# A change to a kernel

A Trainium2 kernel in Tile for eight cores. Each change is traced through the code before it is run; then its result is given, and at the end why.

## The inputs

From the reference program:

~~~python
kernel_name = 'mk_recurrent_d1_jaxref_r8_ba447c'
~~~

The reference program's inputs, by name, type and shape, before any split over the cores:

~~~text
L0_attn_x: bfloat16 [4, 1024, 128]
L0_attn_w_qkv: bfloat16 [128, 384]
L0_attn_b_qkv: bfloat16 [384]
L0_attn_w_out: bfloat16 [128, 128]
L0_attn_b_out: bfloat16 [128]
L0_ffn_gate_w: bfloat16 [16, 128]
L0_ffn_gate_bias: bfloat16 [16]
L0_ffn_Wg: bfloat16 [16, 64, 128]
L0_ffn_Wu: bfloat16 [16, 64, 128]
L0_ffn_Wd: bfloat16 [16, 128, 64]
L0_ffn_Ws_g: bfloat16 [128, 128]
L0_ffn_Ws_u: bfloat16 [128, 128]
L0_ffn_Ws_d: bfloat16 [128, 128]
~~~

## The kernel

This version passes the check below.

~~~python
from concourse import mybir, bass
BF = mybir.dt.bfloat16
F = mybir.dt.float32
I32 = mybir.dt.int32
AF = mybir.ActivationFunctionType
OP = mybir.AluOpType
AX = mybir.AxisListType
E = mybir.EngineType
NEG = -1.0e30
SCALE = 8 ** -0.5
BOUND = 60.0
def input_shard_spec():
    return {"L0_attn_x": (("core_a", "core_b"), None, None)}
def kernel(tc, ins, outs):
    nc = tc.nc
    with (
        tc.sbuf_pool(name="sb", bufs=1) as sb,
        tc.sbuf_pool(name="wk", bufs=3) as wk,
        tc.psum_pool(name="ps", bufs=1) as ps,
    ):
        with tc.manual_schedule():
            build(tc, nc, ins, outs[0], sb, wk, ps)
def build(tc, nc, ins, out, sb, wk, ps):
    V, S, G, T = nc.vector, nc.scalar, nc.gpsimd, nc.tensor
    def U(name, dt=F):
        return ps.tile([128, 2, 512 if dt is F else 1024], dt, name=name, tag="u", bufs=2)
    def P1(name, shape=(128, 512), dt=F):
        return ps.tile(list(shape), dt, name=name, tag="s", bufs=3)
    def mm(o, l, r, st, sp=True):
        return T.matmul(o, lhsT=l, rhs=r, start=st, stop=sp, skip_group_check=True)
    x = ins["L0_attn_x"]
    xs = sb.tile([128, 8, 128], BF, name="xs")
    xv = x[0].rearrange("(s p) d -> p s d", p=128)
    nc.sync.dma_start(out=xs[:, 0:2, :], in_=xv[:, 0:2, :])
    nc.scalar.dma_start(out=xs[:, 2:5, :], in_=xv[:, 2:5, :])
    nc.sync.dma_start(out=xs[:, 5:8, :], in_=xv[:, 5:8, :])
    S.preload_act_table_set("natural_log_exp_and_others")
    wqkv = sb.tile([128, 384], BF, name="wqkv")
    nc.scalar.dma_start(out=wqkv[:], in_=ins["L0_attn_w_qkv"][:, :])
    brow = sb.tile([1, 384], BF, name="brow")
    nc.sync.dma_start(out=brow[:], in_=ins["L0_attn_b_qkv"].rearrange("(o n) -> o n", o=1))
    gw = sb.tile([16, 128], BF, name="gw")
    nc.scalar.dma_start(out=gw[:], in_=ins["L0_ffn_gate_w"][:, :])
    wd = sb.tile([128, 16, 64], BF, name="wd")
    nc.sync.dma_start(out=wd[:], in_=ins["L0_ffn_Wd"].rearrange("e h i -> h e i"))
    wuN = sb.tile([128, 1, 1024], BF, name="wuN")
    nc.sync.dma_start_transpose(out=wuN[:], in_=ins["L0_ffn_Wu"].rearrange("e i h -> (e i) h"))
    wsT = [sb.tile([128, 1, 128], BF, name=f"wsT{i}") for i in range(3)]
    for i, k in ((1, "L0_ffn_Ws_u"), (0, "L0_ffn_Ws_g"), (2, "L0_ffn_Ws_d")):
        nc.sync.dma_start_transpose(out=wsT[i][:], in_=ins[k][:, :])
    wgN = sb.tile([128, 1, 1024], BF, name="wgN")
    nc.sync.dma_start_transpose(out=wgN[:], in_=ins["L0_ffn_Wg"].rearrange("e i h -> (e i) h"))
    gb = sb.tile([128, 16], BF, name="gb")
    nc.sync.dma_start(out=gb[:], in_=ins["L0_ffn_gate_bias"].rearrange("(o n) -> o n", o=1).to_broadcast([128, 16]))
    wo = sb.tile([128, 128], BF, name="wo")
    nc.sync.dma_start(out=wo[0:96, :], in_=ins["L0_attn_w_out"][32:128, :])
    nc.sync.dma_start(out=wo[96:128, :], in_=ins["L0_attn_w_out"][0:32, :])
    bo = sb.tile([1, 128], BF, name="bo")
    nc.sync.dma_start(out=bo[:], in_=ins["L0_attn_b_out"].rearrange("(o n) -> o n", o=1))
    par_sp = nc.sync.snap(nc.sync.partition_id() % 2)
    xo = sb.tile([128, 2, 256], BF, name="xo")
    for c in range(2):
        for jj in range(2):
            nc.sync.dma_start(out=xo[64 * jj : 64 * jj + 64, c, :].rearrange("t (e d) -> t e d", e=2),
                              in_=x[0, bass.ds(par_sp * 128 + 512 * c + 256 * jj, 128)].rearrange("(t e) d -> t e d", e=2))
    fill = sb.tile([128, 512], BF, name="fill")
    V.memset(fill[:], 0.0)
    ones = sb.tile([1, 128], BF, name="ones")
    V.memset(ones[:], 1.0)
    qG = [sb.tile([128, 512], BF, name=f"qG{a}") for a in range(4)]
    for a in range(4):
        V.memset(qG[a][:], 0.0)
    eps = sb.tile([128, 1], F, name="eps")
    V.memset(eps[:], 1e-5)
    par_v = nc.vector.snap(nc.vector.partition_id() % 2)
    vG = sb.tile([128, 8, 4, 9], BF, name="vG")
    V.memset(vG[:, :, :, 8:9], 1.0)
    vL = sb.tile([128, 8, 4, 25], BF, name="vL")
    V.memset(vL[:, :, :, 24:25], 1.0)
    gs8 = sb.tile([128, 4, 8], F, name="gs8")
    V.memset(gs8[:], NEG)
    idn = sb.tile([128, 128], BF, name="idn")
    G.memset(idn[:], 0.0)
    G.affine_select(out=idn[:], in_=idn[:], compare_op=OP.not_equal, fill=1.0, base=0, pattern=[[-1, 128]], channel_multiplier=1)
    xnT = sb.tile([128, 9 * 128], BF, name="xnT")
    G.memset(xnT[:, 0:128], 0.0)
    prow = sb.tile([1, 2, 4, 32], BF, name="prow")
    G.memset(prow[:], 0.0)
    c2 = sb.tile([1, 2], BF, name="c2")
    G.memset(c2[:, 0:1], NEG)
    G.memset(c2[:, 1:2], 0.0)
    for t, row in ((1, 27), (0, 9)):
        V.tensor_copy(prow[:, t, :, row : row + 1], c2[:, bass.ds(par_v, 1)].unsqueeze(1).to_broadcast([1, 4, 1]))
    wqk = sb.tile([128, 4, 4, 32], BF, name="wqk")
    G.memset(wqk[:], 0.0)
    bqk = sb.tile([1, 4, 4, 32], BF, name="bqk")
    G.memset(bqk[:], 0.0)
    G.memset(bqk[:, 0, :, 9:10], 1.0)
    G.memset(bqk[:, 1, :, 8:9], 1.0)
    G.memset(bqk[:, 2, :, 27:28], 1.0)
    G.memset(bqk[:, 3, :, 24:27], 1.0)
    wq, wk_, wv_ = wqkv[:, 0:128], wqkv[:, 128:256], wqkv[:, 256:384]
    bq, bk, bv = brow[:, 0:128], brow[:, 128:256], brow[:, 256:384]
    rm4 = sb.tile([128, 3, 4], F, name="rm4")
    G.memset(rm4[:], 1.0)
    G.affine_select(out=rm4[:], in_=rm4[:], compare_op=OP.is_ge, fill=0.0, base=0, pattern=[[-8, 3], [-32, 4]], channel_multiplier=1)
    G.affine_select(out=rm4[:], in_=rm4[:], compare_op=OP.is_ge, fill=0.0, base=7, pattern=[[8, 3], [32, 4]], channel_multiplier=-1)
    G.affine_select(out=rm4[:], in_=rm4[:], compare_op=OP.not_equal, fill=1.0, base=-24, pattern=[[-1, 3], [-32, 4]], channel_multiplier=1)
    G.affine_select(out=rm4[:], in_=rm4[:], compare_op=OP.not_equal, fill=1.0, base=-27, pattern=[[0, 3], [-32, 4]], channel_multiplier=1)
    rmask = sb.tile([128, 3], F, name="rmask")
    for i, src in ((1, wk_), (0, wq)):
        G.tensor_copy(wqk[:, 2 + i, :, 0:24], src[:, 32:128].rearrange("p (a d) -> p a d", a=4))
        G.tensor_copy(wqk[:, i, :, 0:8], src[:, 0:32].rearrange("p (a d) -> p a d", a=4))
    for i, src in ((0, bq), (1, bk)):
        G.tensor_copy(bqk[:, i, :, 0:8], src[:, 0:32].rearrange("p (a d) -> p a d", a=4))
        G.tensor_copy(bqk[:, 2 + i, :, 0:24], src[:, 32:128].rearrange("p (a d) -> p a d", a=4))
    w4 = wqk[:].rearrange("p t a c -> p t (a c)")
    b4 = bqk[:].rearrange("p t a c -> p t (a c)")
    pr = prow[:].rearrange("p t a c -> p t (a c)")
    maskL = sb.tile([128, 32], BF, name="maskL")
    G.memset(maskL[:], 0.0)
    for h in range(2):
        sl = maskL[64 * h : 64 * h + 64, :]
        G.affine_select(out=sl, in_=sl, compare_op=OP.is_ge, fill=NEG, base=0, pattern=[[-1, 32]], channel_multiplier=1)
        G.affine_select(out=sl, in_=sl, compare_op=OP.is_ge, fill=NEG, base=32, pattern=[[1, 32]], channel_multiplier=-1)
    maskM = sb.tile([128, 32], BF, name="maskM")
    G.tensor_scalar(maskM[:], maskL[:], 0.0, 3.0e38, OP.is_ge, OP.mult)
    hblk = sb.tile([128, 16], F, name="hblk")
    G.memset(hblk[:], 1.0)
    G.affine_select(out=hblk[:], in_=hblk[:], compare_op=OP.is_ge, fill=0.0, base=0, pattern=[[-8, 16]], channel_multiplier=1)
    G.affine_select(out=hblk[:], in_=hblk[:], compare_op=OP.is_ge, fill=0.0, base=7, pattern=[[8, 16]], channel_multiplier=-1)
    maskD = sb.tile([128, 128], BF, name="maskD")
    G.memset(maskD[:], 0.0)
    G.affine_select(out=maskD[:], in_=maskD[:], compare_op=OP.is_ge, fill=NEG, base=0, pattern=[[1, 128]], channel_multiplier=-1)
    r3 = sb.tile([96, 3], F, name="r3")
    G.memset(r3[:], 1.0)
    G.affine_select(out=r3[:], in_=r3[:], compare_op=OP.is_ge, fill=0.0, base=0, pattern=[[-32, 3]], channel_multiplier=1)
    G.affine_select(out=r3[:], in_=r3[:], compare_op=OP.is_ge, fill=0.0, base=31, pattern=[[32, 3]], channel_multiplier=-1)
    i3 = sb.tile([96, 32], BF, name="i3")
    G.tensor_tensor(i3[:], idn[0:96, 0:32], idn[0:96, 32:64], OP.add)
    G.tensor_tensor(i3[:], i3[:], idn[0:96, 64:96], OP.add)
    pg = ps.tile([128, 512], F, name="pg", tag="w", bufs=1)
    mm(pg[:], fill[:, 0:128], fill[:], True, False)
    def warm(n, cols=368):
        for i in range(n):
            mm(pg[:, 144 : 144 + cols], fill[:, 0:128], fill[:, 0:cols], False)
    warm(75, 70)
    bst = sb.tile([128, 8, 6], F, name="bst")
    mv = sb.tile([128, 8, 2], F, name="mv")
    lnv = sb.tile([128, 8], F, name="lnv")
    rstd = sb.tile([128, 8], F, name="rstd")
    nmr = sb.tile([128, 8], F, name="nmr")
    xn = sb.tile([128, 8, 128], BF, name="xn")
    tp = [P1(f"tp{h}", (128, 544), BF) for h in range(2)]
    wdT = sb.tile([128, 8, 128], BF, name="wdT")
    wdv = wd[:].rearrange("h e i -> h (e i)").rearrange("h (p r) -> h r p", r=8)
    wgv = wgN[:, 0, :].rearrange("d (p r) -> d r p", r=8)
    wuv = wuN[:, 0, :].rearrange("d (p r) -> d r p", r=8)
    def wgT(r):
        return wgv[:, r, :] if r < 8 else wsT[0][:, 0, :]
    def wuT(r):
        return wuv[:, r, :] if r < 8 else wsT[1][:, 0, :]
    def wdTr(r):
        return wdT[:, r, :] if r < 8 else wsT[2][:, 0, :]
    gwT = sb.tile([128, 16], BF, name="gwT")
    bcol = sb.tile([128, 8], F, name="bcol")
    bab = sb.tile([128, 2], F, name="bab")
    bvc = sb.tile([128, 1], BF, name="bvc")
    def rs(h):
        r = slice(4 * h, 4 * h + 4)
        S.activation(lnv[:, r], mv[:, r, 1], AF.Ln, bias=eps[:, 0:1])
        S.activation(rstd[:, r], lnv[:, r], AF.Exp, scale=-0.5)
    def nrm_s(lo, hi):
        V.scalar_tensor_tensor(nmr[:, lo:hi], mv[:, lo:hi, 0], -1.0, rstd[:, lo:hi], OP.mult, OP.mult)
        for s in range(lo, hi):
            S.activation(xn[:, s, :], xs[:, s, :], AF.Identity, bias=nmr[:, s : s + 1], scale=rstd[:, s : s + 1])
    def nrm_v(s):
        V.tensor_scalar(xn[:, s, :], xs[:, s, :], mv[:, s, 0:1], rstd[:, s : s + 1], OP.subtract, OP.mult)
    for s in range(4):
        V.bn_stats(bst[:, s, :], xs[:, s, :])
    for s in range(4):
        V.bn_aggr(mv[:, s, :], bst[:, s, :])
    rs(0)
    for s in range(4, 8):
        V.bn_stats(bst[:, s, :], xs[:, s, :])
    for s in range(4, 8):
        V.bn_aggr(mv[:, s, :], bst[:, s, :])
    nrm_s(0, 1)
    rs(1)
    for s in range(1, 4):
        nrm_v(s)
    nrm_s(6, 7)
    T.transpose(tp[1][:, 512:528], gw[:], idn[0:16, 0:16])
    for s in range(4):
        T.transpose(tp[0][:, 128 * s : 128 * s + 128], xn[:, s, :], idn[:])
    nrm_v(4)
    nrm_v(5)
    nrm_v(7)
    V.tensor_copy(xnT[:, bass.ds((1 - par_v) * 128, 512)], tp[0][:, 0:512])
    misc = P1("misc")
    for i, row in enumerate([b4[:, t, :] for t in range(4)] + [bq, bk]):
        mm(misc[:, i : i + 1], row, ones[:, 0:1], i == 0)
    mm(misc[0:96, 6:7], bv[:, 32:128], ones[:, 0:1], False)
    mm(misc[96:128, 6:7], bv[:, 0:32], ones[:, 0:1], False)
    wtp = ps.tile([128, 2, 1024], BF, name="wtp", tag="u", bufs=2)
    for r in range(8):
        T.transpose(wtp[:, 0, 128 * r : 128 * r + 128], wdv[:, r, :], idn[:])
    S.copy(wdT[:].rearrange("p r h -> p (r h)"), wtp[:, 0, :])
    for s in range(4, 8):
        T.transpose(tp[1][:, 128 * (s % 4) : 128 * (s % 4) + 128], xn[:, s, :], idn[:])
    warm(1)
    V.tensor_copy(xnT[:, bass.ds((1 - par_v) * 128 + 512, 512)], tp[1][:, 0:512])
    own = xnT[:, 128 : 128 + 1024].rearrange("p (j two t) -> p j two t", j=4, two=2)[:, :, 0, :]
    V.tensor_copy(bcol[:, 0:7], misc[:, 0:7])
    V.tensor_reduce(rmask[:], rm4[:], AX.X, OP.add)
    V.tensor_copy(gwT[:], tp[1][:, 512:528])
    V.scalar_tensor_tensor(bab[:], bcol[:, 4:6], -1.0, bcol[:, 4:6], OP.mult, OP.max)
    V.tensor_copy(bvc[:], bcol[:, 6:7])
    qT = [sb.tile([128, 512], BF, name=f"qT{t}") for t in range(2)]
    kT = [sb.tile([128, 1024], BF, name=f"kT{t}") for t in range(2)]
    qL = sb.tile([128, 3, 512], BF, name="qL")
    bm = sb.tile([128, 4], F, name="bm")
    bmax = sb.tile([1, 1], F, name="bmax")
    flag = sb.tile([1, 1], I32, name="flag")
    lgv = misc[:, 64:128]
    def kproj(t):
        pk = U("pk")
        for hb in range(2):
            mm(pk[:, hb, :], w4[:, 2 * t + 1, :], xnT[:, 512 * hb : 512 * hb + 512], True, hb == 1)
        mm(pk[:, 0, 0:128], pr[:, t, :], ones[:], False)
        S.activation(kT[t][:], pk[:].rearrange("p b n -> p (b n)"), AF.Identity, bias=bcol[:, 2 * t + 1 : 2 * t + 2])
    def qproj(t):
        pq = P1("pq")
        mm(pq[:], w4[:, 2 * t, :], own, True)
        return pq
    e_ = sb.tile([128, 64], F, name="e_")
    sc = sb.tile([128, 64], F, name="sc")
    pc = [P1("pc0")]
    mm(pc[0][:], wk_, xnT[:, 0:512], True)
    pq1 = qproj(1)
    pc.append(U("pc1"))
    mm(pc[1][:, 0, :], wk_, xnT[:, 512:1024], True)
    S.activation(qT[1][:], pq1[:], AF.Identity, bias=bcol[:, 2:3])
    xnO = sb.tile([128, 512], BF, name="xnO")
    G.tensor_copy(xnO[:].rearrange("p (j t) -> p j t", j=4), own)
    for r in range(3):
        G.tensor_scalar(qL[:, r, :], qT[1][:], rmask[:, r : r + 1], 0.0, OP.mult, OP.add)
    V.tensor_reduce(bm[:, 0:1], pc[0][:], AX.X, OP.max, apply_absolute_value=True)
    V.tensor_reduce(bm[:, 3:4], pc[1][:, 0, :], AX.X, OP.max, apply_absolute_value=True)
    pcq = P1("pcq")
    mm(pcq[:], wq, own, True)
    kproj(1)
    for j in range(4):
        mm(lgv[:, 16 * j : 16 * j + 16], own[:, j, :], gwT[:], True)
    V.tensor_reduce(bm[:, 1:2], pcq[:], AX.X, OP.max, apply_absolute_value=True)
    V.scalar_tensor_tensor(bm[:, 0:1], bm[:, 0:1], bm[:, 3:4], bab[:, 1:2], OP.max, OP.add)
    V.scalar_tensor_tensor(bm[:, 2:3], bm[:, 1:2], bab[:, 0:1], bm[:, 0:1], OP.add, OP.mult)
    kproj(0)
    mm(misc[0:1, 130:146], bm[:, 2:3], hblk[:], True)
    pq0 = qproj(0)
    V.tensor_reduce(bmax[:], misc[0:1, 130:146], AX.X, OP.max)
    V.tensor_scalar(flag[:], bmax[:], BOUND / SCALE, None, OP.is_lt)
    V.tensor_scalar(qT[0][:], pq0[:], bcol[:, 0:1], None, OP.add)
    for a in range(4):
        G.tensor_copy(qG[a][32 * a : 32 * a + 32, :], qT[0][32 * a : 32 * a + 32, :])
    pw = {}
    def vproj(g):
        pw[g] = P1(f"pw{g}")
        for i in range(4):
            j, cp = (4 * g + i) // 2, i % 2
            for p2 in range(2):
                st = 128 * (2 * j + 1) + 64 * cp + 32 * p2 - 32
                mm(pw[g][64 * p2 : 64 * p2 + 64, 96 * i : 96 * i + 96], xnT[:, st : st + 64], wv_[:, 32:128], True)
    for s in range(8):
        mm(misc[:, 256 + 32 * s : 288 + 32 * s], xnT[:, 128 * s : 128 * s + 128], wv_[:, 0:32], False)
    vproj(1)
    mm(pw[1][0:1, 384:512], bvc[:], wo[:], True)
    def l_band():
        u = U("ul")
        for b in range(2):
            mm(u[:, b, 0:384], idn[:], maskL[:].unsqueeze(1).to_broadcast([128, 12, 32]), True, False)
        return u
    band0 = l_band()
    safe = nc.values_load(flag[0:1, 0:1], engines=(E.PE, E.DVE, E.Activation, E.Pool), min_val=0, max_val=1)
    with tc.If(safe == 0):
        true_max(tc, nc, sb, U, P1, mm, qT, kT, qL, qG, rmask, maskD, idn)
    sf = sb.tile([128, 4, 4, 4], F, name="sf")
    hi = sb.tile([128, 16, 2], F, name="hi")
    s2 = sb.tile([128, 16, 2], F, name="s2")
    s1 = sb.tile([128, 4, 4], F, name="s1")
    m8 = sb.tile([128, 4, 8], F, name="m8")
    off = sb.tile([128, 4, 4], F, name="off")
    mk = sb.tile([128, 4, 16], F, name="mk")
    m9 = sb.tile([128, 4, 8], F, name="m9")
    sel = sb.tile([128, 4, 16], F, name="sel")
    ws = sb.tile([128, 4], F, name="ws")
    cw = sb.tile([128, 4, 16], BF, name="cw")
    cwx = sb.tile([128, 4, 128], BF, name="cwx")
    cwb = sb.tile([128, 512], BF, name="cwb")
    up = sb.tile([128, 9, 512], BF, name="up")
    bo2 = sb.tile([1, 128], BF, name="bo2")
    sc4 = sc[:].rearrange("p (j e) -> p j e", j=4)
    sfx = sf[:].rearrange("p j g e -> p (j g) e")
    def vcopy(g):
        V.tensor_copy(vL[:, 4 * g : 4 * g + 4, :, 0:24].rearrange("p s a d -> p (s a) d"), pw[g][:, 0:384].rearrange("p (x d) -> p x d", d=24))
    def vgcopy():
        V.tensor_copy(vG[:, :, :, 0:8].rearrange("p s h d -> p (s h) d"), misc[:, 256:512].rearrange("p (x d) -> p x d", d=8))
    def sigm0():
        S.activation(e_[:], lgv, AF.Exp, scale=-1.0)
    def sigm1():
        V.tensor_scalar(e_[:], e_[:], 1.0, None, OP.add)
        V.reciprocal(sc[:], e_[:])
    def route0():
        V.tensor_tensor(sf[:].rearrange("p j g e -> p j (g e)"), sc4, gb[:].unsqueeze(1).to_broadcast([128, 4, 16]), OP.add)
    def route2():
        V.tensor_tensor(hi[:], sfx[:, :, 0:2], sfx[:, :, 2:4], OP.max)
        V.tensor_tensor(s2[:], sfx[:, :, 0:2], sfx[:, :, 2:4], OP.add)
        V.tensor_tensor(s1[:].rearrange("p j g -> p (j g)"), hi[:, :, 0], hi[:, :, 1], OP.add)
        V.tensor_tensor(s2[:, :, 0], s2[:, :, 0], s2[:, :, 1], OP.max)
    def route3():
        V.tensor_tensor(gs8[:, :, 0:4], s1[:], s2[:, :, 0].rearrange("p (j g) -> p j g", j=4), OP.max)
        for j in range(4):
            V.max(m8[:, j, :], gs8[:, j, :])
    def route4():
        V.tensor_tensor(off[:], gs8[:, :, 0:4], m8[:, :, 1:2].to_broadcast([128, 4, 4]), OP.is_lt)
    def route5():
        V.scalar_tensor_tensor(
            mk[:].rearrange("p j (g e) -> p (j g) e", g=4),
            off[:].rearrange("p j g -> p (j g)").unsqueeze(2).to_broadcast([128, 16, 4]),
            NEG, sfx, OP.mult, OP.add)
    def route6():
        for j in range(4):
            V.max(m9[:, j, :], mk[:, j, :])
    def route7():
        V.tensor_tensor(sel[:], mk[:], m9[:, :, 3:4].to_broadcast([128, 4, 16]), OP.is_ge)
    def route8():
        V.tensor_tensor(sel[:], sel[:], sc4, OP.mult)
    def route9():
        V.tensor_reduce(ws[:], sel[:], AX.X, OP.add)
    def route10():
        V.tensor_scalar(ws[:], ws[:], 1e-20, None, OP.add)
        V.reciprocal(ws[:], ws[:])
    def route12():
        V.scalar_tensor_tensor(cw[:], sel[:], 2.5, ws[:].unsqueeze(2).to_broadcast([128, 4, 16]), OP.mult, OP.mult)
        G.tensor_copy(cwx[:].rearrange("p j (e r) -> p (j e) r", r=8), cw[:].rearrange("p j e -> p (j e)").unsqueeze(2).to_broadcast([128, 64, 8]))
    def cwbc():
        pcb = P1("pcb")
        for j in range(4):
            mm(pcb[:, 128 * j : 128 * j + 128], cwx[:, j, :], idn[:], j == 0)
        V.tensor_copy(cwb[:], pcb[:])
    def upm(r):
        pu = P1("pu")
        mm(pu[:], wuT(r), xnO[:], True)
        if r < 8:
            V.tensor_tensor(up[:, 1 + r, :], pu[:], cwb[:], OP.mult)
        else:
            V.tensor_copy(up[:, 0, :], pu[:])
    def outbias():
        V.tensor_tensor(bo2[:], pw[1][0:1, 384:512], bo[:], OP.add)
    ctxT = sb.tile([128, 512], BF, name="ctxT")
    acc = []
    po = []
    def l_scores(jp, ap, u=None):
        st = u is None
        if st:
            u = U("ul")
        for jj in range(2):
            for c in range(4):
                for b in range(2):
                    a = 2 * ap + b
                    q0 = 128 * (2 * jp + jj) + 32 * c
                    k0 = 128 * (2 * (2 * jp + jj) + 1) + 32 * (c - 1)
                    col = 192 * jj + 96 * (c // 2)
                    p0 = 64 * (c % 2)
                    mm(u[p0 : p0 + 64, b, col : col + 96], kT[1][32 * a : 32 * a + 32, k0 : k0 + 64],
                       qL[32 * a : 32 * a + 32, :, q0 : q0 + 32], st)
        return u, 384
    def l_mask(jp, ap, pt):
        v = pt[:, :, 0:384].rearrange("p b (x q) -> p b x q", q=32)
        V.tensor_tensor(v, v, maskM[:].unsqueeze(1).unsqueeze(1).to_broadcast([128, 2, 12, 32]), OP.min)
    def l_out(jp, ap, pt):
        if not acc:
            acc.extend(P1(f"acc{p2}") for p2 in range(2))
        for jj in range(2):
            for b in range(2):
                for c in range(4):
                    a = 2 * ap + b
                    p2, cp = c % 2, c // 2
                    col = 192 * jj + 96 * cp
                    o = 100 * (2 * jj + cp) + 25 * a
                    mm(acc[p2][0:96, o : o + 25], pt[64 * p2 : 64 * p2 + 64, b, col : col + 96],
                       vL[64 * p2 : 64 * p2 + 64, 2 * (2 * jp + jj) + cp, a, :], True)
    cL = [sb.tile([96, 2, 2, 2, 96], BF, name=f"cL{jp}") for jp in range(2)]
    rl = sb.tile([96, 2, 16], F, name="rl")
    rlm = sb.tile([96, 2, 16, 3], F, name="rlm")
    def l_av(p2):
        return acc[p2][0:96, 0:400].rearrange("p (x n) -> p x n", n=25)
    def l_na(jp):
        for p2 in range(2):
            V.reciprocal(rl[:, p2, :], l_av(p2)[:, :, 24])
    def l_nb(jp):
        V.tensor_tensor(rlm[:].rearrange("p b x r -> p (b x) r"), rl[:].rearrange("p b x -> p (b x)").unsqueeze(2).to_broadcast([96, 32, 3]),
                        r3[:].unsqueeze(1).to_broadcast([96, 32, 3]), OP.mult)
    def l_nc(jp):
        for p2 in range(2):
            V.tensor_tensor(cL[jp][:, :, :, p2, :].rearrange("p j c (a r d) -> p (j c) a r d", a=4, r=3),
                            l_av(p2)[:, :, 0:24].rearrange("p (x a) (r d) -> p x a r d", a=4, d=8),
                            rlm[:, p2, :, :].rearrange("p (x a) r -> p x a r", a=4).unsqueeze(4).to_broadcast([96, 4, 4, 3, 8]), OP.mult)
    ptl = {}
    def l_tr(jp):
        ptl[jp] = P1("ptl")
        for x in range(8):
            mm(ptl[jp][0:96, 32 * x : 32 * x + 32], cL[jp][:, x // 4, (x // 2) % 2, x % 2, :], i3[:], True)
    def l_trc(jp):
        V.tensor_copy(ctxT[0:96, 256 * jp : 256 * jp + 256], ptl[jp][0:96, 0:256])
    def g_scores(hp, slots):
        u = U("ug")
        n = 0
        for s in slots:
            w = 512 - 128 * (s // 2)
            for b in range(2):
                mm(u[:, b, n : n + w], kT[0][:, 128 * s : 128 * s + 128], qG[2 * hp + b][:, 512 - w : 512], True)
            n += w
        return u, n
    def g_mask(hp, slots, pt):
        n = 0
        for s in slots:
            if s % 2:
                v = pt[:, :, n : n + 128]
                G.affine_select(out=v, in_=v, compare_op=OP.is_ge, fill=0.0, base=0, pattern=[[0, 2], [1, 128]], channel_multiplier=-1)
            n += 512 - 128 * (s // 2)
    def g_out(hp, slots, pt):
        n = 0
        for s in slots:
            for b in range(2):
                a = 2 * hp + b
                for j in range(s // 2, 4):
                    c = n + 128 * (j - s // 2)
                    mm(pg[:, 36 * j + 9 * a : 36 * j + 9 * a + 9], pt[:, b, c : c + 128], vG[:, s, a, :], False)
            n += 512 - 128 * (s // 2)
    cG = sb.tile([128, 4, 32], BF, name="cG")
    rg = sb.tile([128, 16], F, name="rg")
    def g_norm(j0, j1):
        gv = pg[:, 36 * j0 : 36 * j1].rearrange("p (h n) -> p h n", n=9)
        r = rg[:, 4 * j0 : 4 * j1]
        V.reciprocal(r, gv[:, :, 8])
        V.tensor_tensor(cG[:, j0:j1, :].rearrange("p j (h d) -> p (j h) d", d=8), gv[:, :, 0:8], r.unsqueeze(2).to_broadcast([128, 4 * (j1 - j0), 8]), OP.mult)
    def g_tr(j0, j1):
        ptg = ps.tile([128, 1024], BF, name="ptg", tag="w", bufs=1)
        for j in range(j0, j1):
            T.transpose(ptg[96:128, 128 * j : 128 * j + 128], cG[:, j, :], idn[:], tile_position=(0, 96))
        return lambda: V.tensor_copy(ctxT[96:128, 128 * j0 : 128 * j1], ptg[96:128, 128 * j0 : 128 * j1])
    def pairs(v, c):
        return v[:, 256 * c : 256 * c + 256].rearrange("d (t e) -> d e t", e=2)
    def obias():
        po.append(P1("po", (128, 2, 2, 128)))
        mm(po[0][:], ones[:, 0:128], bo2[:].unsqueeze(1).to_broadcast([1, 4, 128]), True, False)
    def oproj(c):
        for e in range(2):
            mm(po[0][:, c, e, :], pairs(ctxT, c)[:, e, :], wo[:], False)
    L = [("l", 1, 0), ("l", 1, 1), ("l", 0, 0), ("l", 0, 1)]
    GU = [("g", hp, sl) for sl in ((0,), (1,), (2,), (3,), (4, 5), (6, 7)) for hp in range(2)]
    units = [L[0], L[1], GU[0], GU[1], L[2], GU[2], L[3]] + GU[3:]
    side = {
        0: [lambda: vcopy(0)],
        2: [lambda: l_na(1), lambda: l_nb(1), lambda: l_nc(1)],
        3: [cwbc],
        4: [lambda: upm(0)],
        5: [lambda: l_tr(1), lambda: l_trc(1)],
        6: [lambda: upm(1)],
        7: [lambda: l_na(0), lambda: l_nb(0), lambda: l_nc(0), lambda: upm(2)],
        8: [lambda: warm(1)],
        9: [lambda: upm(3), lambda: upm(4)],
        10: [lambda: l_tr(0), lambda: l_trc(0)],
        11: [lambda: upm(5), lambda: upm(8)],
        12: [lambda: upm(6)],
        13: [lambda: upm(7)],
    }
    every = [sb.tile([128, 8, 256], BF, name=f"every{c}") for c in range(2)]
    mine = [sb.tile([128, 256], BF, name=f"mine{c}") for c in range(2)]
    with tc.collective(replica_groups=[list(range(8))], shared_outs=[e[:] for e in every], sems=2) as cc:
        sco = {}
        act = sb.tile([128, 9, 512], BF, name="act")
        halves = [(c, k0, k1) for c in range(2) for k0, k1 in ((0, 2), (2, 4), (4, 6), (6, 8), (8, 9))]
        hg = {}
        py = {}
        gt = sb.tile([128, 2, 256], BF, name="gt")
        vo = sb.tile([128, 2, 256], F, name="vo")
        def hgm(gs):
            u = P1("hx", (128, 1, 512)) if gs == (4,) else U("hg")
            for i, g in enumerate(gs):
                c, k0, k1 = halves[g]
                hg[g] = u[:, i, 0 : 256 * (k1 - k0)]
                for k in range(k0, k1):
                    o = 256 * (k - k0)
                    mm(hg[g][:, o : o + 256], wgT((k + 8) % 9), xnO[:, 256 * c : 256 * c + 256], k == k0)
        def gate(g):
            c, k0, k1 = halves[g]
            w = 256 * (k1 - k0)
            sg = wk.tile([128, 512], BF, name="sg", bufs=6)
            S.activation(sg[:, 0:w], hg[g], AF.Silu)
            V.tensor_tensor(act[:, k0:k1, 256 * c : 256 * c + 256], sg[:, 0:w].rearrange("p (k n) -> p k n", n=256), up[:, k0:k1, 256 * c : 256 * c + 256], OP.mult)
        def residual(c):
            py[c] = P1(f"py{c}", (128, 2, 128))
            for e in range(2):
                mm(py[c][:, e, :], pairs(xnO, c)[:, e, :], idn[:], e == 0, False)
        def down(g):
            c, k0, k1 = halves[g]
            for k in range(k0, k1):
                for e in range(2):
                    mm(py[c][:, e, :], pairs(act[:, k, :], c)[:, e, :], wdTr((k + 8) % 9), False, k == 8)
        def finish_a(c):
            S.activation(gt[:, c, :], py[c][:].rearrange("p e d -> p (e d)"), AF.Silu)
        def finish_b(c):
            V.tensor_tensor(vo[:, c, :], gt[:, c, :], po[0][:, c, :, :].rearrange("p e d -> p (e d)"), OP.mult)
        def finish_c(c):
            V.tensor_tensor(mine[c][:], vo[:, c, :], xo[:, c, :], OP.add)
            cc.remote_dma_broadcast_einops(every[c][:], mine[c][:], remote_sem=cc.sems[c], repeat="R p f -> S p R f")
        ov = out.rearrange("b (h jj p t e) d -> h jj p t b (e d)", h=2, jj=2, p=2, e=2)
        def store(c, engines):
            cc.wait_inc(cc.sems[c], 16, acquire=[every[c][:]])
            ev = every[c][:].rearrange("(jj t) (b p) f -> jj p t b f", jj=2, p=2)
            for jj in range(2):
                for p in range(2):
                    engines[2 * jj + p].dma_start(out=ov[c, jj, p], in_=ev[jj, p])
        def scores(i):
            if i < len(units):
                t = units[i]
                sco[i] = g_scores(*t[1:]) if t[0] == "g" else l_scores(*t[1:], l_band() if i < 2 else None)
            else:
                hgm(((0, 1), (2, 3))[i - len(units)])
        pts = {}
        def outp(i):
            t = units[i]
            (l_out if t[0] == "l" else g_out)(*t[1:], pts[i])
        sigm0()
        sigm1()
        sco[0] = l_scores(*units[0][1:], band0)
        scores(1)
        vcopy(1)
        vproj(0)
        route0()
        outbias()
        route2()
        route3()
        vgcopy()
        route4()
        route5()
        route6()
        route7()
        route8()
        route9()
        route10()
        route12()
        warm(2)
        due = {}
        for i in range(len(units)):
            due.setdefault(i + 1, []).append(i)
        for i in range(len(units)):
            u, n = sco[i]
            t = units[i]
            pt = pts[i] = wk.tile([128, 2, 512], BF, name="pt", bufs=5)
            S.activation(pt[:, :, 0:n], u[:, :, 0:n], AF.Exp, scale=SCALE)
            if t[0] == "g":
                g_mask(*t[1:], pt)
            elif i > 1:
                l_mask(*t[1:], pt)
            scores(i + 2)
            if i in (1, 3):
                warm(1)
            for k in due.get(i, []):
                outp(k)
            for f in side.get(i, []):
                f()
        outp(len(units) - 1)
        hgm((4,))
        residual(0)
        obias()
        g_norm(0, 4)
        tail = []
        pe = {
            0: [],
            1: [lambda: hgm((5, 6)), lambda: tail.append(g_tr(0, 4)), lambda: down(0), lambda: down(1)],
            2: [lambda: tail[0](), lambda: down(2)],
            3: [lambda: hgm((7, 8)), lambda: down(3)],
            4: [lambda: down(4), lambda: oproj(0), lambda: oproj(1)],
            5: [lambda: residual(1), lambda: down(5)],
            6: [lambda: hgm((9,)), lambda: down(6)],
            7: [lambda: finish_a(0), lambda: finish_b(0), lambda: down(7)],
            8: [lambda: finish_c(0), lambda: down(8)],
            9: [lambda: down(9)],
        }
        for g in range(len(halves)):
            gate(g)
            for f in pe[g]:
                f()
        for f in (finish_a, finish_b, finish_c):
            f(1)
        store(0, (nc.sync,) * 4)
        store(1, (nc.gpsimd, nc.sync, nc.sync, nc.sync))
def true_max(tc, nc, sb, U, P1, mm, qT, kT, qL, qG, rmask, maskD, idn):
    V, G, T = nc.vector, nc.gpsimd, nc.tensor
    band = sb.tile([128, 160], BF, name="band")
    G.memset(band[:], 0.0)
    G.affine_select(out=band[:], in_=band[:], compare_op=OP.is_ge, fill=NEG, base=0, pattern=[[1, 160]], channel_multiplier=-1)
    G.affine_select(out=band[:], in_=band[:], compare_op=OP.is_ge, fill=NEG, base=32, pattern=[[-1, 160]], channel_multiplier=1)
    selm = sb.tile([16, 2, 4, 32], BF, name="selm")
    G.memset(selm[:], 0.0)
    G.affine_select(out=selm[:, 0, :, 8:9], in_=selm[:, 0, :, 8:9], compare_op=OP.not_equal, fill=1.0, base=0, pattern=[[-1, 4], [0, 1]], channel_multiplier=1)
    G.affine_select(out=selm[:, 1, :, 24:27], in_=selm[:, 1, :, 24:27], compare_op=OP.not_equal, fill=1.0, base=-4, pattern=[[-3, 4], [-1, 3]], channel_multiplier=1)
    kL = sb.tile([128, 3, 1024], BF, name="kL")
    for r in range(3):
        V.tensor_scalar(kL[:, r, :], kT[1][:], rmask[:, r : r + 1], None, OP.mult)
    fu = [U("fu0")] * 2
    nm = sb.tile([128, 16], F, name="nm")
    nmb = sb.tile([128, 16], BF, name="nmb")
    mT = sb.tile([16, 512], BF, name="mT")
    for j in range(4):
        ns = 2 * j + 2
        for a in range(4):
            u = fu[a % 2]
            uf = u[:].rearrange("p b n -> p (b n)")
            for lo in range(0, ns, 4):
                hi = min(lo + 4, ns)
                mm(uf[:, 128 * lo : 128 * hi], qT[0][32 * a : 32 * a + 32, 128 * j : 128 * j + 128], kT[0][32 * a : 32 * a + 32, 128 * lo : 128 * hi], True, hi != ns)
            mm(uf[:, 128 * ns - 128 : 128 * ns], maskD[:], idn[:], False)
            V.tensor_reduce(nm[:, a : a + 1], uf[:, 0 : 128 * ns], AX.X, OP.max)
        for a in range(4):
            u = fu[a % 2]
            k0 = 128 * (2 * j + 1) - 32
            mm(u[:, 0, 0:480], idn[:], band[:].unsqueeze(1).to_broadcast([128, 3, 160]), True, False)
            mm(u[:, 0, 0:480], qT[1][32 * a : 32 * a + 32, 128 * j : 128 * j + 128], kL[32 * a : 32 * a + 32, :, k0 : k0 + 160], False)
            V.tensor_reduce(nm[:, 4 + 3 * a : 7 + 3 * a], u[:, 0, 0:480].rearrange("p (r n) -> p r n", r=3), AX.X, OP.max)
        V.tensor_scalar(nmb[:], nm[:], -1.0, None, OP.mult)
        mm(fu[0][0:16, 0, 0:128], nmb[:], idn[:], True)
        V.tensor_copy(mT[:, 128 * j : 128 * j + 128], fu[0][0:16, 0, 0:128])
    for t in range(2):
        mm(fu[t][:, 0, :], selm[:, t, :, :].rearrange("p a c -> p (a c)"), mT[:], True)
        V.tensor_tensor(qT[t][:], qT[t][:], fu[t][:, 0, :], OP.add)
    for r in range(3):
        V.tensor_scalar(qL[:, r, :], qT[1][:], rmask[:, r : r + 1], None, OP.mult)
    for a in range(4):
        V.tensor_copy(qG[a][32 * a : 32 * a + 32, :], qT[0][32 * a : 32 * a + 32, :])
~~~

## The check

Each version is built for the chip and then run in the instruction-level simulator with its race detector on. The run must end, and the outputs must be finite and agree with the reference within bounds. A version can fail by a data race, a semaphore race, a deadlock, NaN or inf, wrong values, a read of memory that it has not written, or a refusal by the build. The simulator fills memory that was never written with NaN and refuses most reads of bytes that still belong to an earlier tile. Tile gives a tile its slot at its first write; tiles of one tag take their slots in the order in which the code first writes them, while other ready work may be reordered; a deadlock over slots is found when the kernel is built.

## Change 1, to the kernel above

~~~diff
--- before.py
+++ after.py
@@ -462,19 +462,19 @@
     GU = [("g", hp, sl) for sl in ((0,), (1,), (2,), (3,), (4, 5), (6, 7)) for hp in range(2)]
     units = [L[0], L[1], GU[0], GU[1], L[2], GU[2], L[3]] + GU[3:]
     side = {
-        0: [lambda: vcopy(0)],
-        2: [lambda: l_na(1), lambda: l_nb(1), lambda: l_nc(1)],
+        2: [lambda: l_na(1), lambda: l_nb(1)],
         3: [cwbc],
-        4: [lambda: upm(0)],
-        5: [lambda: l_tr(1), lambda: l_trc(1)],
-        6: [lambda: upm(1)],
-        7: [lambda: l_na(0), lambda: l_nb(0), lambda: l_nc(0), lambda: upm(2)],
+        4: [lambda: warm(1), lambda: vcopy(0), lambda: l_nc(1)],
+        5: [lambda: warm(1), lambda: upm(0)],
+        6: [lambda: l_tr(1), lambda: l_trc(1)],
+        7: [lambda: l_na(0), lambda: l_nb(0), lambda: l_nc(0), lambda: upm(1)],
         8: [lambda: warm(1)],
-        9: [lambda: upm(3), lambda: upm(4)],
+        9: [lambda: upm(2), lambda: upm(3)],
         10: [lambda: l_tr(0), lambda: l_trc(0)],
-        11: [lambda: upm(5), lambda: upm(8)],
-        12: [lambda: upm(6)],
-        13: [lambda: upm(7)],
+        11: [lambda: upm(4), lambda: upm(8)],
+        12: [lambda: upm(5)],
+        13: [lambda: upm(6)],
+        14: [lambda: upm(7)],
     }
     every = [sb.tile([128, 8, 256], BF, name=f"every{c}") for c in range(2)]
     mine = [sb.tile([128, 256], BF, name=f"mine{c}") for c in range(2)]
@@ -555,7 +555,7 @@
         warm(2)
         due = {}
         for i in range(len(units)):
-            due.setdefault(i + 1, []).append(i)
+            due.setdefault(i + (2 if i == 4 else 1), []).append(i)
         for i in range(len(units)):
             u, n = sco[i]
             t = units[i]
~~~

### Trace

1. Hunks in order.
 - Hunk 1, `side`: `vcopy(0)` (reads PSUM `pw0`, writes `vL[:, 0:4]`) moves from trip 0 to trip 4. `l_nc(1)` moves from trip 2 to trip 4. `l_tr(1)` and `l_trc(1)` move from trip 5 to 6. `upm(0..7)` each move later, `upm(7)` to a new key 14. `warm(1)` is added in trips 4 and 5. `cwbc` stays at trip 3. Tag "s" (three slots) is touched throughout.
 - Hunk 2, `due`: `outp(4)`, the first `l_out` of jp 0, moves from trip 5 to 6. It touches `acc`, `pts[4]` and `vL`.

2. Keys. `units` holds 4 L and 12 GU, 16 in all, so trips are 0..15 and key 14 is reached. Every r from 0 to 8 occurs once: 0 at trip 5, 1 at 7, 2 and 3 at 9, 4 and 8 at 11, 5 at 12, 6 at 13, 7 at 14. All of `up` is written before `gate(0)`, which follows the loop. No `upm` is lost.

3. `due` by hand. i=0→1, 1→2, 2→3, 3→4, 4→6, 5→6, 6→7, ..., 14→15, with 15 handled by `outp(len(units) - 1)`. At trip 5 the list is empty. At trip 6 it is [4, 5], in that order. Every unit is still consumed once.

4. Does `outp(4)` read `vL` before it is written? `l_out(0, 0, ...)` reads `vL[..., 2 * (2 * jp + jj) + cp, a, :]` with jp=0, so s is 0..3. These come from `vcopy(0)` in trip 4's side, before trip 6. `outp(0)` and `outp(1)` (jp=1) read s 4..7, from `vcopy(1)` ahead of the loop. Column 24 was set to 1.0 by the memset. The data order is sound.

5. Does `outp(4)` overwrite `acc` before jp 1 is evacuated? `if not acc: acc.extend(...)` creates `acc0` and `acc1` once only, so jp 0 reuses the same two tiles. `l_nc(1)` reads them in trip 4, and `outp(4)` writes them in trip 6. Had it stayed at trip 5 it would also have come after. `rl` and `rlm` are written at trip 2, `rlm` is used at trip 4 and both are rewritten at trip 7. Values hold here.

6. `pt` has five buffers. At trip 6 the live ones are pt4, pt5 and pt6 at most, with pt4 released by `outp(4)` in that trip. pt9 is the first to need pt4's place. There is room.

7. Tag "s" must be walked, because readers of it moved past an allocation. First writes in code order up to the end of the loop: tp1, tp0, misc, pc0, pq (t=1), pcq, pq0, pw1, pw0, acc0, acc1, pcb, then pu and ptl tiles. There are three slots.
 - At `vproj(0)`, before the loop: `misc` is still to be read by `vgcopy()`; `pw1` has had `vcopy(1)` but is still to be read by `outbias()`; `pw0` takes the third slot.
 - `outbias()` releases `pw1` and `vgcopy()` releases `misc`, both ahead of the loop.
 - Trip 1: `outp(0)` first writes `acc0` and `acc1`. They take the slots of `misc` and `pw1`. `pw0` remains in the third.

8. How long is each held? `acc0` and `acc1` are the same tiles for both jp, last read by `l_nc(0)` in trip 7. So between trips 1 and 7 only the third slot can rotate. In the old code, `vcopy(0)` at trip 0 emptied it, so `pcb` at trip 3 got it. In the new code the only reader of `pw0` is `vcopy(0)`, at trip 4.

9. Trip 3 with the new code. `cwbc` does `pcb = P1("pcb")`, then `mm(pcb[:, 128 * j : ...], cwx[:, j, :], idn[:], j == 0)` on the tensor engine, then `V.tensor_copy(cwb[:], pcb[:])`. All three slots are held by `acc0`, `acc1` and `pw0`. The first matmul into `pcb` needs a release.
 - Releasing `pw0` requires `V.tensor_copy(vL[...], pw[0]...)` in trip 4's side, on the vector engine.
 - In code order that copy stands behind `V.tensor_copy(cwb[:], pcb[:])`, which needs the `pcb` matmuls.
 - Releasing `acc0` or `acc1` requires `l_nc(0)` at trip 7, later still.

 In code order this is a closed cycle: matmul into `pcb` → release of `pw0` → `vcopy(0)` → vector copy of `pcb` → matmul into `pcb`.

10. Can a reordering lift `vcopy(0)` ahead of the `pcb` copy? Its inputs, `pw0` from `vproj(0)`, are ready long before, so a free scheduler could pick it. The whole build, however, runs under `with tc.manual_schedule():`, whose name and the kernel's hand-placed `warm` calls point to code order per engine. The Trainium skill's PSUM page describes the ScalarE and VectorE queues as strict FIFO, so once the vector queue has the two copies in code order, the second cannot pass the first. How far `manual_schedule` still lets ready work move is not printed. The passing code offers no counterexample: `fu = [U("fu0")] * 2` uses one tile because `band0` holds the other slot, and every earlier tile in "s" has its readers issued before the tile that needs its slot.

11. Does the tensor side offer an escape? Trip 3 issues `outp(2)` and then `cwbc`. After the blocked matmul come the trip 4 scores, `outp(3)` and `warm(1)`, none of which release an "s" slot. No third tile is free to lend.

12. Remaining places.
 - `l_tr(1)` at trip 6 would need the same third slot, after `upm(0)` at trip 5 has been read. That is consistent.
 - `upm(1)` at trip 7 follows `l_nc(0)`, so slots are free.
 - The added `warm(1)` calls write `pg[:, 144:512]` with start False and a zero operand. The attention columns 0..143 are untouched and `pg` is still live until `g_norm`.
 - No operand becomes illegal and no semaphore is touched.

13. Weighing. Values, reads of unwritten memory and bank use all hold. The one fault is at trip 3: `pcb` asks for a fourth slot of a three-slot tag, while the reader that would free `pw0` is issued one trip later behind `pcb`'s own reader on the same engine. In code order that is certain on every run, and it should be reported at build time as a slot deadlock. The only doubt is whether the scheduler may pull `vcopy(0)` forward. The forecast is a deadlock.

Verdict before the run: it deadlocks (chance of passing: 9 in 100).

### Result

The version deadlocked.

~~~text
concourse.bass_interp.DeadlockException: Deadlock detected!
Tile pcb_820 (needed by I-821, InstMatmult from kernel.py::30) is waiting for a slot of tag 's' of pool 'ps' (bufs=3); all of that tag's slots are held by acc0_750, acc1_751, pw0_703.
If the tiles on a line above must be live at the same time, raise bufs= for their tag or give some of them another tag.
Core 0, ins I-822, InstMatmult from kernel.py::30 deadlocked waiting for instruction I-821, InstMatmult from kernel.py::30 to start in instruction I-822
Core 0, ins I-823, InstMatmult from kernel.py::30 deadlocked waiting for instruction I-821, InstMatmult from kernel.py::30 to start in instruction I-823
Core 0, ins I-825, InstTensorCopy from kernel.py::350 deadlocked waiting for instruction I-823, InstMatmult from kernel.py::30 to complete in instruction I-825
Core 0, ins I-825, InstTensorCopy from kernel.py::350 deadlocked waiting for instruction I-822, InstMatmult from kernel.py::30 to complete in instruction I-825
Core 0, ins I-825, InstTensorCopy from kernel.py::350 deadlocked waiting for instruction I-821, InstMatmult from kernels/tile
~~~

## Trying a fix

Step 9 found it: the message's pcb_820, needed by matmul I-821, waits while acc0_750, acc1_751 and pw0_703 hold all three slots of "s". The repair issues vcopy(0) before cwbc; placing it first in trip 3 still keeps it later than before the change.

~~~diff
--- before.py
+++ after.py
@@ -464,6 +464,6 @@
     side = {
         2: [lambda: l_na(1), lambda: l_nb(1)],
-        3: [cwbc],
-        4: [lambda: warm(1), lambda: vcopy(0), lambda: l_nc(1)],
+        3: [lambda: vcopy(0), cwbc],
+        4: [lambda: warm(1), lambda: l_nc(1)],
         5: [lambda: warm(1), lambda: upm(0)],
         6: [lambda: l_tr(1), lambda: l_trc(1)],
~~~

The vector copy out of pw0 now precedes pcb, so its slot rotates through pcb, the pu of trip 5 and the ptl of trip 6, each read before the next. acc0 and acc1 are read by l_nc(1) at trip 4 before outp(4) at trip 6, and freed at trip 7 before upm(1). vL is filled in time, and pt stays within five buffers. A hidden second fault in the moved calls is the remaining, small risk. Chance of passing: 93 in 100.

The patched version passed the check.

The run confirms that reading `pw0` before `pcb` is written ends the deadlock and that the rest of the change passes the check; the patched version was not run on a chip. The patch cures the fault for the check. It gives up only the last trip of delay for `vcopy(0)`. Moving `cwbc` behind `vcopy(0)` in trip 4, ahead of `upm(0)` in trip 5, looks equally possible but was not tried.

## Why change 1 failed

The deciding rule comes from the stated check: a tile gets its slot at its first write, and tiles of one tag are first written in code order. A tile's last reader must therefore be able to run before the tile that needs its slot. Before the change, `0: [lambda: vcopy(0)]` ensured this: it emptied the one slot of "s" that `acc0` and `acc1` leave free, ahead of `cwbc` in trip 3.

On a chip. The build stops while the instructions are being ordered, so no program exists and nothing reaches a chip.

The trace in hindsight. Steps 7 to 9 decided it: the slot walk gave the holders and the waiting tile before the run.

Step 1 is false where it says that `upm(0..7)` each move later: `upm(3)` stays in trip 9, and only the other seven move to a later trip. Nothing turned on it.

Step 10 left open whether `manual_schedule` might lift `vcopy(0)` ahead of the `pcb` copy, and rested there partly on the name of an unseen builder call. The result settles that it did not. The patched version keeps `l_nc(1)` in trip 4 and the later `outp(4)`, so those moves, examined in steps 4 and 5, were harmless under the check.

To carry over. When a change moves the last reader of a tile later under a manual schedule, list the tiles of that tag first written between the old and the new place, and count the slots still held at each. A tile that finds none free closes a cycle if the moved reader must in turn wait for that tile and no other holder of the tag's slots can be released without it either, as here, where the waiting tile's own reader is issued ahead of the moved one on the same engine, and `l_nc(0)`, which would free `acc0` and `acc1`, comes later still.
